# A change to a kernel

A Trainium2 kernel in raw Bass. Each change is traced through the code before it is run; then its result is given, and at the end why.

## The inputs

From the reference program:

~~~python
kernel_name = 'mk_adj_ffn_d1_adj_r2_beff75'
_drawn_inputs = setup_inputs
def setup_inputs(seed: int=0):
    np.random.seed(seed)
    _w = jnp.asarray
    def _rec_inputs():
        import jax
        import jax.numpy as jnp
        _gk = jax.random.key(seed)
        x = -0.0002928 + 1 * jax.random.normal(jax.random.fold_in(_gk, 1), (4096, 256), jnp.float32)
        _a = jax.random.bernoulli(jax.random.fold_in(_gk, 2), 0.000488281, (4096, 4096))
        _a = jnp.logical_or(_a, jnp.swapaxes(_a, -1, -2))
        _a = jnp.logical_or(_a, jnp.eye(4096, dtype=bool))
        _af = _a.astype(jnp.float32)
        _af = _af * jax.random.uniform(jax.random.fold_in(_gk, 3), (4096, 4096), jnp.float32, 0.05, 5.41998)
        adj = _af
        return (x, adj)
    x, adj = _rec_inputs()
    def _L0_gnn_setup():
        import jax, jax.numpy as jnp
        import numpy as np
        N = 4096
        D = 256
        EPS = 1e-12
        key = jax.random.key(seed)
        k1, k2 = jax.random.split(key)
        cur = jax.random.normal(k1, (N, D), dtype=jnp.float32)
        incidence_m = jax.random.normal(k2, (N, N), dtype=jnp.float32)
        return {'cur': cur, 'incidence_m': incidence_m}
    _L0_gnn_all = _L0_gnn_setup()
    _L0_gnn_in = {k: v for k, v in _L0_gnn_all.items() if k in ()}
    del _L0_gnn_all
    def _L0_ffn_setup():
        import jax, jax.numpy as jnp
        import numpy as np
        MAX_THRESHOLD = 0.25
        B, S, D, E = (8, 2048, 256, 8)
        key = jax.random.key(seed)
        ks = jax.random.split(key, 5)
        scale = 1.0 / np.sqrt(D)
        return {'inputs': jax.random.normal(ks[0], (B, S, D), dtype=jnp.float32), 'W_gate': jax.random.normal(ks[1], (D, E), dtype=jnp.float32) * scale, 'b_gate': jnp.zeros((E,), dtype=jnp.float32), 'W_thr': jax.random.normal(ks[2], (D, 1), dtype=jnp.float32) * scale, 'b_thr': jnp.zeros((1,), dtype=jnp.float32), 'W_exp': jax.random.normal(ks[3], (E, D, D), dtype=jnp.float32) * scale, 'b_exp': jnp.zeros((E, D), dtype=jnp.float32)}
    _L0_ffn_all = _L0_ffn_setup()
    _L0_ffn_in = {k: v for k, v in _L0_ffn_all.items() if k in ('W_gate', 'b_gate', 'W_thr', 'b_thr', 'W_exp', 'b_exp')}
    del _L0_ffn_all
    return {'x': x, 'adj': adj, 'L0_ffn_W_gate': _L0_ffn_in['W_gate'], 'L0_ffn_b_gate': _L0_ffn_in['b_gate'], 'L0_ffn_W_thr': _L0_ffn_in['W_thr'], 'L0_ffn_b_thr': _L0_ffn_in['b_thr'], 'L0_ffn_W_exp': _L0_ffn_in['W_exp'], 'L0_ffn_b_exp': _L0_ffn_in['b_exp']}
def setup_inputs(seed=0):
    import zlib
    import numpy as np
    out = dict(_drawn_inputs(seed))
    spreads = {'L0_ffn_b_gate': (0.0, 0.1), 'L0_ffn_b_exp': (0.0, 0.1)}
    factors = {}
    for name, (base, spread) in spreads.items():
        noise = np.random.default_rng([zlib.crc32(name.encode()), seed]).standard_normal(out[name].shape)
        drawn = base * np.exp(spread * noise) if base else spread * noise
        out[name] = jnp.asarray(drawn.astype(out[name].dtype))
    for name, factor in factors.items():
        out[name] = (out[name] * factor).astype(out[name].dtype)
    return out
~~~

## The kernel

This version passes the check below.

~~~python
from contextlib import ExitStack
import concourse.bass as bass
from concourse import mybir
F32 = mybir.dt.float32
F32R = mybir.dt.float32r
BF16 = mybir.dt.bfloat16
ALU = mybir.AluOpType
ACT = mybir.ActivationFunctionType
AX = mybir.AxisListType
P = 128
LN_EPS = 1e-5
NORM_EPS = 1e-12
MAX_THRESHOLD = 0.25
def program(nc, x, adj, w_gate, b_gate, w_thr, b_thr, w_exp, b_exp, out):
    N, D = x.shape
    E = w_exp.shape[0]
    DH = D // P
    R = 4
    ROWS = R * P
    G = N // ROWS
    J = N // P
    CB = 4
    C = J // CB
    CW = CB * P
    NE = E + 1
    NEP = E + 2
    XC = 8
    XS = 4
    XB = J // XC
    TP = 3
    WC = 4
    WE = DH * E // WC
    HL = 4
    AHEAD = 2
    PAIR = 2
    ITEMS = E // PAIR + 1
    BLOCK_SUMS = E + 1
    COUNT_STEPS = 2
    GATE_STEPS = 16
    SMALL_LOADS = 2 * R + 3
    BACK_AT = (9, 12)
    STAT_AT = 14
    NORMAL_AT = 17
    TURN_AT = (18, 21)
    GATE_AT = 23
    WEIGHT_AT = 28
    FIRST_ITEMS = 12
    NORMS_AFTER = 6
    INC_AFTER = (7, 8, 10, 11)
    TURN_AFTER = (9, 10)
    COUNT_AT = 6
    WEIGHT_SPLITS = (8, 9, 22, 24)
    EARLY = 2
    adj_rows = adj.rearrange("(g p r) c -> g p r c", p=P, r=R)
    x_rows = x.rearrange("(g p r) d -> g p r d", p=P, r=R)
    out_rows = out.rearrange("(g p r) d -> g p r d", p=P, r=R)
    x_blocks = x.rearrange("(k b p) d -> k p b d", p=P, b=XB)
    w_rows = w_exp.rearrange("e (h p) f -> h p e f", p=P)
    with ExitStack() as ctx:
        def sb(name, shape, dt=F32):
            return ctx.enter_context(nc.sbuf_tensor(name, shape, dt))
        def ps(name, shape):
            return ctx.enter_context(nc.psum_tensor(name, shape, F32))
        def sem(name):
            return ctx.enter_context(nc.semaphore(name))
        inc = sb("inc", [P, R, N])
        xn_hi = sb("xn_hi", [P, J, D], F32R)
        xn_lo = sb("xn_lo", [P, J, D], F32R)
        w_hi = sb("w_hi", [P, DH, E * D], F32R)
        w_lo = sb("w_lo", [P, DH, E * D], F32R)
        stage = sb("stage", [P, 2, XB * D])
        t_hi = sb("t_hi", [P, HL, ROWS], F32R)
        t_lo = sb("t_lo", [P, HL, ROWS], F32R)
        x_res = sb("x_res", [P, R, D])
        x1 = sb("x1", [P, R, D])
        x2_hi = sb("x2_hi", [P, DH, ROWS], F32R)
        x2_lo = sb("x2_lo", [P, DH, ROWS], F32R)
        signs = sb("signs", [P, 2, CW], BF16)
        ident = sb("ident", [P, P])
        minus_half = sb("minus_half", [P, XB])
        sign_bias = sb("sign_bias", [P, 1])
        half = sb("half", [P, R])
        sign_sum = sb("sign_sum", [P, R, C])
        sign_row = sb("sign_row", [P, R])
        count = sb("count", [P, R])
        root = sb("root", [P, R])
        norm = sb("norm", [P, R])
        degree_part = sb("degree_part", [P, R, C])
        degree = sb("degree", [P, R])
        inv_degree = sb("inv_degree", [P, R])
        stats0 = sb("stats0", [P, XB, 6])
        parts0 = sb("parts0", [P, 3, XB])
        mean0 = sb("mean0", [P, 2, XB])
        var0 = sb("var0", [P, 2, XB])
        rstd0 = sb("rstd0", [P, 2, XB])
        stats = sb("stats", [P, R, 6])
        parts = sb("parts", [P, 3, R])
        mean = sb("mean", [P, R])
        var = sb("var", [P, R])
        rstd = sb("rstd", [P, R])
        gate_raw = sb("gate_raw", [P, DH, NEP])
        gate_w = sb("gate_w", [P, DH, 2 * NEP], F32R)
        gate_bias = sb("gate_bias", [P, R, NE])
        bias_sb = sb("bias_sb", [E, D])
        logits = sb("logits", [P, R, NE])
        top = sb("top", [P, R])
        shifted = sb("shifted", [P, R, NE])
        expd = sb("expd", [P, R, NE])
        total = sb("total", [P, R])
        inv_total = sb("inv_total", [P, R])
        thr_den = sb("thr_den", [P, R])
        thr = sb("thr", [P, R])
        adapted = sb("adapted", [P, R, E])
        weight = sb("weight", [P, R, E])
        wsum = sb("wsum", [P, R])
        wsum1 = sb("wsum1", [P, R])
        inv_wsum = sb("inv_wsum", [P, R])
        weight_n = sb("weight_n", [P, R, E])
        agg_t = stage[:, 0, :]
        xn2 = stage[:, 1, :]
        weight_t = stage[0:E, 1, 0:ROWS]
        x_in = (stage[:, 0, :], stage[:, 1, :], x_res[:, :, :].rearrange("p r d -> p (r d)"),
                x1[:, :, :].rearrange("p r d -> p (r d)"))
        agg = [ps(f"agg{h}", [P, ROWS]) for h in range(DH)]
        tp = [ps(f"tp{k}", [P, ROWS]) for k in range(TP)]
        ffn = [ps(f"ffn{k}", [P, PAIR * D]) for k in range(2)]
        misc = ps("misc", [P, 512])
        gate_out = misc[:, 0:R * 2 * NEP].rearrange("p (r e) -> p r e", r=R)
        stage_landed = [sem(f"stage_landed{k}") for k in range(XS)]
        adj_landed = [sem(f"adj_landed{c}") for c in range(C)]
        x_res_landed = sem("x_res_landed")
        small_landed = sem("small_landed")
        stored = sem("stored")
        zeroed = sem("zeroed")
        consts_ready = sem("consts_ready")
        var0_ready = sem("var0_ready")
        rstd0_ready = sem("rstd0_ready")
        stats0_ready = sem("stats0_ready")
        merge0_step = sem("merge0_step")
        xn_ready = sem("xn_ready")
        xn_hi_ready = sem("xn_hi_ready")
        xn_lo_ready = sem("xn_lo_ready")
        w_hi_ready = sem("w_hi_ready")
        w_lo_ready = sem("w_lo_ready")
        counted = sem("counted")
        count_step = sem("count_step")
        root_ready = sem("root_ready")
        norm_ready = sem("norm_ready")
        scaled = sem("scaled")
        inc_ready = sem("inc_ready")
        transposed = sem("transposed")
        hi_ready = sem("hi_ready")
        lo_ready = sem("lo_ready")
        multiplied = sem("multiplied")
        degree_step = sem("degree_step")
        agg_out = sem("agg_out")
        agg_back = sem("agg_back")
        x1_ready = sem("x1_ready")
        stats_ready = sem("stats_ready")
        merge_step = sem("merge_step")
        var_ready = sem("var_ready")
        rstd_ready = sem("rstd_ready")
        xn2_ready = sem("xn2_ready")
        x2_turned = sem("x2_turned")
        x2_hi_ready = sem("x2_hi_ready")
        x2_lo_ready = sem("x2_lo_ready")
        gate_ready = sem("gate_ready")
        gate_step = sem("gate_step")
        exp_ready = sem("exp_ready")
        weight_turned = sem("weight_turned")
        weight_t_ready = sem("weight_t_ready")
        experts_ready = sem("experts_ready")
        combined = sem("combined")
        def after(g, per, n):
            return g * per + n
        def x_part(t, k):
            return t[:, k * XB:(k + 1) * XB, :]
        def w_part(t, k):
            h, e = divmod(k * WE, E)
            return t[:, h, e * D:(e + WE) * D]
        def passes(fn, engine):
            for first in range(2):
                fn(first, first)
            with engine.Fori(2, G - 1) as g:
                fn(g, None)
            fn(G - 1, G - 1)
        def has_experts(known):
            return known is None or known >= 2
        def chunk(c):
            return slice(c * CW, (c + 1) * CW)
        def sums(n):
            r, q = divmod(n, ITEMS)
            return r * BLOCK_SUMS + min((q + 1) * PAIR, E) + q // (ITEMS - 1)
        block = ctx.enter_context(nc.Block())
        @block.sync
        def _(sp):
            def load_adj(g, c):
                sp.dma_start(inc[:, :, chunk(c)], adj_rows[g, :, :, chunk(c)]).then_inc(adj_landed[c], 16)
            def load_x_res(g):
                sp.dma_start(x_res[:, :, :], x_rows[g]).then_inc(x_res_landed, 16)
            def store(g, half):
                sp.wait_ge(combined, after(g, R * BLOCK_SUMS, (2 * half + 2) * BLOCK_SUMS))
                sp.dma_start(out_rows[g, :, 2 * half:2 * half + 2, :],
                             x1[:, 2 * half:2 * half + 2, :]).then_inc(stored, 16)
            for k in range(XC):
                if k >= XS:
                    sp.wait_ge(xn_hi_ready, k - XS + 1)
                    sp.wait_ge(xn_lo_ready, k - XS + 1)
                sp.dma_start(x_in[k % XS].rearrange("p (b d) -> p b d", d=D), x_blocks[k]
                             ).then_inc(stage_landed[k % XS], 16)
                if k >= XS - 1:
                    load_adj(0, k - XS + 1)
            for c in range(XC - XS + 1, C):
                load_adj(0, c)
            sp.wait_ge(xn_hi_ready, XC)
            sp.wait_ge(xn_lo_ready, XC)
            load_x_res(0)
            for e in range(R):
                sp.dma_start(gate_bias[:, e, 0:E], b_gate.rearrange("(a e) -> a e", a=1).to_broadcast([P, E])
                             ).then_inc(small_landed, 16)
                sp.dma_start(gate_bias[:, e, E:NE], b_thr.rearrange("(a e) -> a e", a=1).to_broadcast([P, 1])
                             ).then_inc(small_landed, 16)
            sp.dma_start(bias_sb[:, :], b_exp).then_inc(small_landed, 16)
            sp.wait_ge(zeroed, 1)
            with nc.allow_non_contiguous_dma(reason="gate weights of a few bytes a row"):
                sp.dma_start(gate_raw[:, :, 0:E], w_gate.rearrange("(h p) e -> p h e", p=P)
                             ).then_inc(small_landed, 16)
                sp.dma_start(gate_raw[:, :, E:NE], w_thr.rearrange("(h p) e -> p h e", p=P)
                             ).then_inc(small_landed, 16)
            def load_weights(k):
                if k >= 2:
                    sp.wait_ge(w_hi_ready, k - 1)
                    sp.wait_ge(w_lo_ready, k - 1)
                h, e = divmod(k * WE, E)
                sp.dma_start(stage[:, k % 2, :].rearrange("p (e f) -> p e f", e=WE),
                             w_rows[h, :, e:e + WE, :]).then_inc(stage_landed[k % 2], 16)
            for k in range(2):
                load_weights(k)
            def group(g, known):
                if has_experts(known):
                    store(g - 2, 0)
                for c in range(C):
                    if known != G - 1:
                        sp.wait_ge(transposed, after(g, J, (c + 1) * CB))
                        load_adj(g + 1, c)
                    if c == 1 and has_experts(known):
                        store(g - 2, 1)
                    if c == C // 2 and known == 0:
                        for k in range(2, WC):
                            load_weights(k)
                    if c == C // 2 and known != 0:
                        sp.wait_ge(x1_ready, after(g - 1, R, R))
                        load_x_res(g)
            passes(group, sp)
            for g in (G - 2, G - 1):
                for half in range(2):
                    store(g, half)
            sp.wait_ge(stored, 16 * 2 * G)
        @block.gpsimd
        def _(pool):
            nc.gpsimd.memset(gate_raw[:, :, :], 0.0).then_inc(zeroed, 1)
            nc.gpsimd.memset(ident[:, :], 0.0).then_inc(zeroed, 1)
            nc.gpsimd.memset(minus_half[:, :], -0.5).then_inc(consts_ready, 1)
            nc.gpsimd.memset(half[:, :], 0.5).then_inc(consts_ready, 1)
            nc.gpsimd.memset(sign_bias[:, :], -2.0 ** -120).then_inc(consts_ready, 1)
            pool.wait_ge(zeroed, 2)
            nc.gpsimd.affine_select(out=ident[:, :], in_=ident[:, :], compare_op=ALU.not_equal, fill=1.0,
                                    base=0, pattern=[[-1, P]], channel_multiplier=1).then_inc(consts_ready, 1)
            pool.wait_ge(consts_ready, 4)
            def first_low(k):
                pool.wait_ge(xn_hi_ready, k + 1)
                nc.gpsimd.tensor_tensor(x_part(xn_lo, k), x_in[k % XS].rearrange("p (b d) -> p b d", d=D),
                                        x_part(xn_hi, k).bitcast(F32), ALU.subtract).then_inc(xn_lo_ready, 1)
            for k in range(XC):
                pool.wait_ge(var0_ready, k + 1)
                nc.gpsimd.tensor_tensor(rstd0[:, k % 2, :], var0[:, k % 2, :], minus_half[:, 0:XB], ALU.pow
                                        ).then_inc(rstd0_ready, 1)
                if k >= 1:
                    first_low(k - 1)
            first_low(XC - 1)
            def scale_rows(g, c, r):
                if c == 0 and r == 0:
                    pool.wait_ge(norm_ready, g + 1)
                    nc.gpsimd.tensor_tensor(inc[:, r, chunk(c)], inc[:, r, chunk(c)],
                                            norm[:, r:r + 1].to_broadcast([P, CW]), ALU.mult).then_inc(scaled, 1)
                else:
                    nc.gpsimd.tensor_scalar(inc[:, r, chunk(c)], inc[:, r, chunk(c)], norm[:, r:r + 1], 1.0,
                                            ALU.mult, ALU.mult).then_inc(scaled, 1)
            def group(g, known):
                pool.wait_ge(count_step, after(g, COUNT_STEPS, 2))
                nc.gpsimd.tensor_tensor(root[:, :], count[:, :], half[:, :], ALU.pow).then_inc(root_ready, 1)
                for c in range(C):
                    for r in range(R):
                        scale_rows(g, c, r)
                if known != 0:
                    inverse_deviation(g - 1)
            def inverse_deviation(g):
                pool.wait_ge(var_ready, g + 1)
                nc.gpsimd.tensor_tensor(rstd[:, :], var[:, :], minus_half[:, 0:R], ALU.pow
                                        ).then_inc(rstd_ready, 1)
            passes(group, pool)
            inverse_deviation(G - 1)
        @block.scalar
        def _(act):
            def count_rows(g, c, r):
                if r == 0:
                    act.wait_ge(adj_landed[c], after(g, 16, 16))
                if r % 2 == 0 and not (isinstance(g, int) and g * C + c + r == 0):
                    act.wait_ge(counted, after(g, R * C, c * R + r))
                nc.scalar.activation(signs[:, r % 2, :], inc[:, r, chunk(c)], ACT.Sign,
                                     bias=sign_bias[:, 0:1], scale=2.0 ** 100,
                                     accum_out=sign_sum[:, r, c:c + 1]).then_inc(counted, 1)
            def high(g, known, j):
                act.wait_ge(transposed, after(g, J, j + 1))
                if j >= HL:
                    act.wait_ge(multiplied, after(g, J, j - HL + 1))
                elif known != 0:
                    act.wait_ge(multiplied, after(g, J, j - HL + 1))
                nc.scalar.activation(t_hi[:, j % HL, :], tp[j % TP][:, :], ACT.Copy).then_inc(hi_ready, 1)
            def split_weights(k):
                act.wait_ge(stage_landed[k % 2], 16 * (XC // XS + k // 2 + 1))
                nc.scalar.activation(w_part(w_hi, k), stage[:, k % 2, :], ACT.Copy).then_inc(w_hi_ready, 1)
            def post(g, j):
                for h in range(DH):
                    if j == TURN_AT[h] + 1:
                        act.wait_ge(x2_turned, after(g, DH, h + 1))
                        nc.scalar.activation(x2_hi[:, h, :], misc[:, :], ACT.Copy).then_inc(x2_hi_ready, 1)
                if j == GATE_AT + 2:
                    act.wait_ge(gate_step, after(g, GATE_STEPS, 5))
                    nc.scalar.activation(expd[:, :, :], shifted[:, :, :], ACT.Exp).then_inc(exp_ready, 1)
                if j == WEIGHT_AT + 1:
                    act.wait_ge(weight_turned, g + 1)
                    nc.scalar.activation(weight_t, misc[0:E, :], ACT.Copy).then_inc(weight_t_ready, 1)
            act.wait_ge(consts_ready, 4)
            for k in range(XC):
                act.wait_ge(xn_ready, k + 1)
                nc.scalar.activation(x_part(xn_hi, k), x_in[k % XS].rearrange("p (b d) -> p b d", d=D),
                                     ACT.Copy).then_inc(xn_hi_ready, 1)
                if k >= 2:
                    for r in range(R):
                        count_rows(0, k - 2, r)
            for c in range(XC - 2, C):
                for r in range(R):
                    count_rows(0, c, r)
            def group(g, known):
                for j in range(AHEAD):
                    high(g, known, j)
                for j in range(J):
                    if j + AHEAD < J:
                        high(g, known, j + AHEAD)
                    n = j - COUNT_AT
                    if 0 <= n < (C - 2) * R and known != G - 1:
                        if n == 0:
                            act.wait_ge(count_step, after(g, COUNT_STEPS, 1))
                        count_rows(g + 1, n // R, n % R)
                    if known != 0:
                        post(g - 1, j)
                    if known == 0 and j in WEIGHT_SPLITS:
                        split_weights(WEIGHT_SPLITS.index(j))
                if known == 0:
                    act.wait_ge(small_landed, 16 * SMALL_LOADS)
                    nc.scalar.activation(gate_w[:, :, 0:NEP], gate_raw[:, :, :], ACT.Copy).then_inc(w_hi_ready, 1)
                if known != G - 1:
                    for r in range(R):
                        count_rows(g + 1, C - 2, r)
                act.wait_ge(multiplied, after(g, J, J))
                for h in range(DH):
                    if known != 0 and h == 0:
                        act.wait_ge(agg_back, after(g - 1, 2, 2))
                    nc.scalar.activation(agg_t[:, h * ROWS:(h + 1) * ROWS], agg[h][:, :], ACT.Copy
                                         ).then_inc(agg_out, 1)
                if known != G - 1:
                    for r in range(R):
                        count_rows(g + 1, C - 1, r)
            passes(group, act)
            for j in range(J):
                post(G - 1, j)
        @block.vector
        def _(dve):
            def low(g, j):
                dve.wait_ge(hi_ready, after(g, J, j + 1))
                nc.vector.tensor_tensor(t_lo[:, j % HL, :], tp[j % TP][:, :], t_hi[:, j % HL, :].bitcast(F32),
                                        ALU.subtract).then_inc(lo_ready, 1)
            def norms(g):
                dve.wait_ge(counted, after(g, R * C, R * C))
                nc.vector.tensor_reduce(sign_row[:, :], sign_sum[:, :, :], AX.X, ALU.add).then_inc(count_step, 1)
                dve.wait_ge(count_step, after(g, COUNT_STEPS, 1))
                nc.vector.tensor_scalar(count[:, :], sign_row[:, :], float(N), 0.5, ALU.add, ALU.mult
                                        ).then_inc(count_step, 1)
                dve.wait_ge(root_ready, g + 1)
                nc.vector.tensor_scalar(norm[:, :], root[:, :], NORM_EPS, None, ALU.max).then_inc(norm_ready, 1)
            def make_inc(g, c, r):
                dve.wait_ge(scaled, after(g, R * C, c * R + r + 1))
                part = inc[:, r, chunk(c)]
                nc.vector.scalar_tensor_tensor(part, part, 0.0, part, ALU.is_gt, ALU.add,
                                               accum_out=degree_part[:, r, c:c + 1]).then_inc(inc_ready, 1)
            def degrees(g):
                dve.wait_ge(inc_ready, after(g, R * C, R * C))
                nc.vector.tensor_reduce(degree[:, :], degree_part[:, :, :], AX.X, ALU.add).then_inc(degree_step, 1)
                dve.wait_ge(degree_step, after(g, 2, 1))
                nc.vector.reciprocal(inv_degree[:, :], degree[:, :]).then_inc(degree_step, 1)
            def merge(st, mean_out, var_out, tmp, step, done, var_done):
                m0, q0, m1, q1 = (st[:, :, n] for n in (1, 2, 4, 5))
                nc.vector.tensor_tensor(tmp[:, 0, :], m0, m1, ALU.add).then_inc(done, 1)
                nc.vector.tensor_tensor(tmp[:, 1, :], m0, m1, ALU.subtract).then_inc(done, 1)
                nc.vector.tensor_tensor(tmp[:, 2, :], q0, q1, ALU.add).then_inc(done, 1)
                step(1)
                nc.vector.tensor_scalar(mean_out, tmp[:, 0, :], 0.5, None, ALU.mult)
                step(2)
                nc.vector.scalar_tensor_tensor(tmp[:, 1, :], tmp[:, 1, :], 0.25, tmp[:, 1, :], ALU.mult, ALU.mult
                                               ).then_inc(done, 1)
                step(3)
                nc.vector.tensor_scalar(tmp[:, 2, :], tmp[:, 2, :], 1.0 / D, LN_EPS, ALU.mult, ALU.add
                                        ).then_inc(done, 1)
                step(5)
                nc.vector.tensor_tensor(var_out, tmp[:, 1, :], tmp[:, 2, :], ALU.add).then_inc(var_done, 1)
            def add_aggregate(g, r):
                if r % 2 == 0:
                    dve.wait_ge(agg_back, after(g, 2, r // 2 + 1))
                if r == 0:
                    dve.wait_ge(x_res_landed, after(g, 16, 16))
                    if not (isinstance(g, int) and g == 0):
                        dve.wait_ge(stored, after(g, 32, 0))
                    dve.wait_ge(degree_step, after(g, 2, 2))
                nc.vector.scalar_tensor_tensor(x1[:, r, :], misc[:, (r % 2) * D:(r % 2 + 1) * D],
                                               inv_degree[:, r:r + 1], x_res[:, r, :], ALU.mult, ALU.add
                                               ).then_inc(x1_ready, 1)
            def statistics(g):
                for r in range(R):
                    dve.wait_ge(x1_ready, after(g, R, r + 1))
                    nc.vector.bn_stats(stats[:, r, :], x1[:, r, :]).then_inc(stats_ready, 1)
                dve.wait_ge(stats_ready, after(g, R, R))
                merge(stats, mean[:, :], var[:, :], parts, lambda n: dve.wait_ge(merge_step, after(g, 5, n)), merge_step, var_ready)
            def normalise(g):
                dve.wait_ge(rstd_ready, g + 1)
                for r in range(R):
                    nc.vector.tensor_scalar(xn2[:, r * D:(r + 1) * D], x1[:, r, :], mean[:, r:r + 1], rstd[:, r:r + 1],
                                            ALU.subtract, ALU.mult).then_inc(xn2_ready, 1)
            def turn_low(g, h):
                dve.wait_ge(x2_hi_ready, after(g, DH, h + 1))
                nc.vector.tensor_tensor(x2_lo[:, h, :], misc[:, :], x2_hi[:, h, :].bitcast(F32), ALU.subtract
                                        ).then_inc(x2_lo_ready, 1)
            wide = lambda a: a[:, :].unsqueeze(2).to_broadcast([P, R, E])
            def gate_exponents(g):
                def step(n):
                    dve.wait_ge(gate_step, after(g, GATE_STEPS, n))
                dve.wait_ge(gate_ready, g + 1)
                nc.vector.tensor_tensor(logits[:, :, :], gate_out[:, :, 0:NE], gate_bias[:, :, :], ALU.add
                                        ).then_inc(gate_step, 1)
                step(1)
                nc.vector.tensor_tensor(logits[:, :, :], gate_out[:, :, NEP:NEP + NE], logits[:, :, :], ALU.add
                                        ).then_inc(gate_step, 1)
                step(2)
                nc.vector.tensor_reduce(top[:, :], logits[:, :, 0:E], AX.X, ALU.max).then_inc(gate_step, 1)
                nc.vector.tensor_scalar(shifted[:, :, E:NE], logits[:, :, E:NE], -1.0, None, ALU.mult
                                        ).then_inc(gate_step, 1)
                step(3)
                nc.vector.tensor_tensor(shifted[:, :, 0:E], logits[:, :, 0:E], wide(top), ALU.subtract
                                        ).then_inc(gate_step, 1)
            def gate_weights(g):
                def step(n):
                    dve.wait_ge(gate_step, after(g, GATE_STEPS, n))
                dve.wait_ge(exp_ready, g + 1)
                nc.vector.tensor_reduce(total[:, :], expd[:, :, 0:E], AX.X, ALU.add).then_inc(gate_step, 1)
                nc.vector.tensor_scalar(thr_den[:, :], expd[:, :, E], 1.0, None, ALU.add).then_inc(gate_step, 1)
                step(6)
                nc.vector.reciprocal(inv_total[:, :], total[:, :]).then_inc(gate_step, 1)
                step(7)
                nc.vector.reciprocal(thr[:, :], thr_den[:, :]).then_inc(gate_step, 1)
                step(8)
                nc.vector.tensor_tensor(adapted[:, :, :], expd[:, :, 0:E], wide(inv_total), ALU.mult
                                        ).then_inc(gate_step, 1)
                step(10)
                nc.vector.scalar_tensor_tensor(adapted[:, :, :], wide(thr), -MAX_THRESHOLD, adapted[:, :, :],
                                               ALU.mult, ALU.add).then_inc(gate_step, 1)
                step(11)
                nc.vector.scalar_tensor_tensor(weight[:, :, :], adapted[:, :, :], 0.0, adapted[:, :, :],
                                               ALU.is_ge, ALU.mult).then_inc(gate_step, 1)
                step(12)
                nc.vector.tensor_reduce(wsum[:, :], weight[:, :, :], AX.X, ALU.add).then_inc(gate_step, 1)
                step(13)
                nc.vector.scalar_tensor_tensor(wsum1[:, :], wsum[:, :], 0.0, wsum[:, :], ALU.is_equal, ALU.add
                                               ).then_inc(gate_step, 1)
                step(14)
                nc.vector.reciprocal(inv_wsum[:, :], wsum1[:, :]).then_inc(gate_step, 1)
                step(15)
                nc.vector.tensor_tensor(weight_n[:, :, :], weight[:, :, :], wide(inv_wsum), ALU.mult
                                        ).then_inc(gate_step, 1)
            def combine(g, n, acc):
                r, q = divmod(n, ITEMS)
                dve.wait_ge(experts_ready, after(g, R * ITEMS, n + 1))
                bank = ffn[n % 2]
                if q < ITEMS - 1:
                    for i in range(PAIR):
                        e = q * PAIR + i
                        if e > 0:
                            dve.wait_ge(combined, after(g, R * BLOCK_SUMS, r * BLOCK_SUMS + e))
                        nc.vector.scalar_tensor_tensor(acc[:, r, :], bank[:, i * D:(i + 1) * D],
                                                       weight_n[:, r, e:e + 1], acc[:, r, :],
                                                       ALU.mult, ALU.add).then_inc(combined, 1)
                else:
                    dve.wait_ge(combined, after(g, R * BLOCK_SUMS, r * BLOCK_SUMS + E))
                    nc.vector.tensor_tensor(acc[:, r, :], bank[:, 0:D], acc[:, r, :], ALU.add
                                            ).then_inc(combined, 1)
            def post(g, j):
                for n in range(2):
                    if j == BACK_AT[n] + 1:
                        add_aggregate(g, 2 * n)
                        add_aggregate(g, 2 * n + 1)
                if j == STAT_AT:
                    statistics(g)
                if j == NORMAL_AT:
                    normalise(g)
                for h in range(DH):
                    if j == TURN_AT[h] + 1:
                        turn_low(g, h)
                if j == GATE_AT + 1:
                    gate_exponents(g)
                if j == GATE_AT + 3:
                    gate_weights(g)
            dve.wait_ge(consts_ready, 4)
            def first_statistics(k):
                xs = x_in[k % XS].rearrange("p (b d) -> p b d", d=D)
                dve.wait_ge(stage_landed[k % XS], 16 * (k // XS + 1))
                for b in range(XB):
                    nc.vector.bn_stats(stats0[:, b, :], xs[:, b, :]).then_inc(stats0_ready, 1)
                dve.wait_ge(stats0_ready, (k + 1) * XB)
                merge(stats0, mean0[:, k % 2, :], var0[:, k % 2, :], parts0,
                      lambda n: dve.wait_ge(merge0_step, 5 * k + n), merge0_step, var0_ready)
            def first_normalise(k):
                xs = x_in[k % XS].rearrange("p (b d) -> p b d", d=D)
                dve.wait_ge(rstd0_ready, k + 1)
                for b in range(XB):
                    last = nc.vector.tensor_scalar(xs[:, b, :], xs[:, b, :], mean0[:, k % 2, b:b + 1],
                                                   rstd0[:, k % 2, b:b + 1], ALU.subtract, ALU.mult)
                last.then_inc(xn_ready, 1)
            first_statistics(0)
            for k in range(1, XC):
                first_statistics(k)
                first_normalise(k - 1)
            first_normalise(XC - 1)
            def group(g, known):
                for n in range(FIRST_ITEMS):
                    if has_experts(known):
                        combine(g - 2, n, x1)
                    if n == NORMS_AFTER:
                        norms(g)
                    if n in INC_AFTER:
                        part = INC_AFTER.index(n)
                        for r in range(R // 2):
                            make_inc(g, part // 2, part % 2 * R // 2 + r)
                    if n in TURN_AFTER:
                        low(g, TURN_AFTER.index(n))
                for j in range(J):
                    if j + AHEAD < J:
                        low(g, j + AHEAD)
                    c, r = EARLY + j // R, j % R
                    if c < C:
                        make_inc(g, c, r)
                    if has_experts(known) and FIRST_ITEMS + j < R * ITEMS:
                        combine(g - 2, FIRST_ITEMS + j, x1)
                    if known != 0:
                        post(g - 1, j)
                    if known == 0 and j in WEIGHT_SPLITS:
                        k = WEIGHT_SPLITS.index(j)
                        dve.wait_ge(w_hi_ready, k + 1)
                        nc.vector.tensor_tensor(w_part(w_lo, k), stage[:, k % 2, :], w_part(w_hi, k).bitcast(F32),
                                                ALU.subtract).then_inc(w_lo_ready, 1)
                if known == 0:
                    dve.wait_ge(w_hi_ready, WC + 1)
                    nc.vector.tensor_tensor(gate_w[:, :, NEP:2 * NEP], gate_raw[:, :, :],
                                            gate_w[:, :, 0:NEP].bitcast(F32), ALU.subtract).then_inc(w_lo_ready, 1)
                degrees(g)
            passes(group, dve)
            for n in range(R * ITEMS):
                combine(G - 2, n, x1)
            for j in range(J):
                post(G - 1, j)
            for n in range(R * ITEMS):
                combine(G - 1, n, x1)
        @block.tensor
        def _(pe):
            def turn(g, j):
                if j % CB == 0:
                    pe.wait_ge(inc_ready, after(g, R * C, (j // CB + 1) * R))
                for r in range(R):
                    mm = nc.tensor.transpose(tp[j % TP][:, r * P:(r + 1) * P], inc[:, r, j * P:(j + 1) * P],
                                             ident[:, :])
                mm.then_inc(transposed, 1)
            def multiply(g, known, j):
                pe.wait_ge(lo_ready, after(g, J, j + 1))
                if j == 0 and known != 0:
                    pe.wait_ge(agg_out, after(g - 1, DH, DH))
                for h in range(DH):
                    f = slice(h * P, (h + 1) * P)
                    parts = ((xn_lo, t_hi), (xn_hi, t_lo), (xn_hi, t_hi))
                    for n, (a, b) in enumerate(parts):
                        mm = nc.tensor.matmul(agg[h][:, :], a[:, j, f], b[:, j % HL, :],
                                              start=(j == 0 and n == 0), stop=(j == J - 1 and n == len(parts) - 1))
                mm.then_inc(multiplied, 1)
            def experts(g, n):
                r, q = divmod(n, ITEMS)
                rows = slice(r * P, (r + 1) * P)
                if n >= 2:
                    pe.wait_ge(combined, after(g, R * BLOCK_SUMS, sums(n - 2)))
                bank = ffn[n % 2]
                if q < ITEMS - 1:
                    cols = slice(q * PAIR * D, (q + 1) * PAIR * D)
                    parts = [(a, b, h) for h in range(DH)
                             for a, b in ((x2_lo, w_hi), (x2_hi, w_lo), (x2_hi, w_hi))]
                    for i, (a, b, h) in enumerate(parts):
                        mm = nc.tensor.matmul(bank[:, :], a[:, h, rows], b[:, h, cols],
                                              start=(i == 0), stop=(i == len(parts) - 1))
                else:
                    if r == 0:
                        pe.wait_ge(weight_t_ready, g + 1)
                    mm = nc.tensor.matmul(bank[:, 0:D], weight_t[:, rows], bias_sb[:, :], start=True, stop=True)
                mm.then_inc(experts_ready, 1)
            def post(g, j):
                for n in range(2):
                    if j == BACK_AT[n]:
                        pe.wait_ge(agg_out, after(g, DH, DH))
                        if n == 1:
                            pe.wait_ge(x1_ready, after(g, R, 2))
                        for r in (2 * n, 2 * n + 1):
                            for h in range(DH):
                                col = (r % 2) * D + h * P
                                mm = nc.tensor.transpose(misc[:, col:col + P],
                                                         agg_t[:, h * ROWS + r * P:h * ROWS + (r + 1) * P], ident[:, :])
                        mm.then_inc(agg_back, 1)
                for h in range(DH):
                    if j == TURN_AT[h]:
                        if h == 0:
                            pe.wait_ge(xn2_ready, after(g, R, R))
                        else:
                            pe.wait_ge(x2_lo_ready, after(g, DH, h))
                        for r in range(R):
                            mm = nc.tensor.transpose(misc[:, r * P:(r + 1) * P],
                                                     xn2[:, r * D + h * P:r * D + (h + 1) * P], ident[:, :])
                        mm.then_inc(x2_turned, 1)
                if j == GATE_AT:
                    pe.wait_ge(x2_lo_ready, after(g, DH, DH))
                    parts = [(a, gate_w, h) for h in range(DH) for a in (x2_lo, x2_hi)]
                    for r in range(R):
                        for i, (a, b, h) in enumerate(parts):
                            mm = nc.tensor.matmul(gate_out[:, r, :], a[:, h, r * P:(r + 1) * P], b[:, h, :],
                                                  start=(i == 0), stop=(i == len(parts) - 1))
                    mm.then_inc(gate_ready, 1)
                if j == WEIGHT_AT:
                    pe.wait_ge(gate_step, after(g, GATE_STEPS, GATE_STEPS))
                    for r in range(R):
                        mm = nc.tensor.transpose(misc[0:E, r * P:(r + 1) * P], weight_n[:, r, :], ident[:, :])
                    mm.then_inc(weight_turned, 1)
            pe.wait_ge(consts_ready, 4)
            pe.wait_ge(xn_lo_ready, XC)
            def group(g, known):
                if known == 1:
                    pe.wait_ge(w_lo_ready, WC + 1)
                    pe.wait_ge(small_landed, 16 * SMALL_LOADS)
                for n in range(FIRST_ITEMS):
                    if has_experts(known):
                        experts(g - 2, n)
                    if n in TURN_AFTER:
                        turn(g, TURN_AFTER.index(n))
                for j in range(J):
                    if j + AHEAD < J:
                        turn(g, j + AHEAD)
                    multiply(g, known, j)
                    if has_experts(known) and FIRST_ITEMS + j < R * ITEMS:
                        experts(g - 2, FIRST_ITEMS + j)
                    if known != 0:
                        post(g - 1, j)
            passes(group, pe)
            for n in range(R * ITEMS):
                experts(G - 2, n)
            for j in range(J):
                post(G - 1, j)
            for n in range(R * ITEMS):
                experts(G - 1, n)
_INS = ['x', 'adj', 'L0_ffn_W_gate', 'L0_ffn_b_gate', 'L0_ffn_W_thr', 'L0_ffn_b_thr', 'L0_ffn_W_exp', 'L0_ffn_b_exp']
_OUTS = [((4096, 256), 'float32')]
def kernel(**inputs):
    import numpy as _np
    import concourse.bacc as _bacc
    from concourse import mybir as _mybir
    from concourse.bass_utils import run_bass_kernel_spmd as _run
    nc = _bacc.Bacc("TRN2", target_bir_lowering=False, num_devices=1)
    arrays, args = {}, []
    for name in _INS:
        a = _np.ascontiguousarray(inputs[name])
        arrays[f"in_{name}_dram"] = a
        args.append(nc.dram_tensor(f"in_{name}_dram", a.shape, _mybir.dt.from_np(a.dtype), kind="ExternalInput").ap())
    for i, (shape, dtype) in enumerate(_OUTS):
        dt = _mybir.dt.from_np(_np.dtype(dtype))
        args.append(nc.dram_tensor(f"out_{i}_dram", shape, dt, kind="ExternalOutput").ap())
    program(nc, *args)
    r = _run(nc, [arrays], core_ids=[0])
    return r.results[0]["out_0_dram"]
~~~

## The check

Each version is built for the chip and then run in the instruction-level simulator with its race detector on. The run must end, and the outputs must be finite and agree with the reference within bounds. A version can fail by a data race, a semaphore race, a deadlock, NaN or inf, wrong values, a read of memory that it has not written, or a refusal by the build. The simulator fills memory that was never written with NaN and refuses most reads of bytes that still belong to an earlier tile. The race detector takes semaphore waits and drains, with what follows from them, as order. Queue order serves between TensorE's matmuls and transposes, except in the row-tile case below; on another engine it does not order a compute instruction's write after an earlier compute instruction's read, whatever the distance. It also counts as data races, when nothing orders them, two engines on one PSUM bank and 32-partition quadrant, reads included; two matmuls from different row tiles of one tiling mode into one bank and quadrant; and two Pool instructions in which different Q7 cores both read or both write the same 16 partitions, the cores being counted from each operand's start partition. A wait on an engine's compute instruction covers its earlier compute instructions. Most reads of SBUF or PSUM bytes last written under another tensor's name are refused, padding included.

## Change 1, to the kernel above

~~~diff
--- before.py
+++ after.py
@@ -27,9 +27,10 @@
     XC = 8
     XS = 4
     XB = J // XC
-    TP = 3
+    TP = 2
     WC = 4
     WE = DH * E // WC
+    FB = 3
     HL = 4
     AHEAD = 2
     PAIR = 2
@@ -41,13 +42,13 @@
     BACK_AT = (9, 12)
     STAT_AT = 14
     NORMAL_AT = 17
-    TURN_AT = (18, 21)
-    GATE_AT = 23
-    WEIGHT_AT = 28
+    TURN_AT = (20, 23)
+    GATE_AT = 25
+    WEIGHT_AT = 30
     FIRST_ITEMS = 12
-    NORMS_AFTER = 6
-    INC_AFTER = (7, 8, 10, 11)
-    TURN_AFTER = (9, 10)
+    NORMS_AFTER = 3
+    INC_AFTER = (5, 6, 7, 9)
+    TURN_AFTER = (8, 10)
     COUNT_AT = 6
     WEIGHT_SPLITS = (8, 9, 22, 24)
     EARLY = 2
@@ -123,7 +124,7 @@
                 x1[:, :, :].rearrange("p r d -> p (r d)"))
         agg = [ps(f"agg{h}", [P, ROWS]) for h in range(DH)]
         tp = [ps(f"tp{k}", [P, ROWS]) for k in range(TP)]
-        ffn = [ps(f"ffn{k}", [P, PAIR * D]) for k in range(2)]
+        ffn = [ps(f"ffn{k}", [P, PAIR * D]) for k in range(FB)]
         misc = ps("misc", [P, 512])
         gate_out = misc[:, 0:R * 2 * NEP].rearrange("p (r e) -> p r e", r=R)
         stage_landed = [sem(f"stage_landed{k}") for k in range(XS)]
@@ -489,7 +490,7 @@
             def combine(g, n, acc):
                 r, q = divmod(n, ITEMS)
                 dve.wait_ge(experts_ready, after(g, R * ITEMS, n + 1))
-                bank = ffn[n % 2]
+                bank = ffn[n % FB]
                 if q < ITEMS - 1:
                     for i in range(PAIR):
                         e = q * PAIR + i
@@ -601,9 +602,9 @@
             def experts(g, n):
                 r, q = divmod(n, ITEMS)
                 rows = slice(r * P, (r + 1) * P)
-                if n >= 2:
-                    pe.wait_ge(combined, after(g, R * BLOCK_SUMS, sums(n - 2)))
-                bank = ffn[n % 2]
+                if n >= FB:
+                    pe.wait_ge(combined, after(g, R * BLOCK_SUMS, sums(n - FB)))
+                bank = ffn[n % FB]
                 if q < ITEMS - 1:
                     cols = slice(q * PAIR * D, (q + 1) * PAIR * D)
                     parts = [(a, b, h) for h in range(DH)
~~~

### Trace

1. The diff, hunk by hunk.
   - Constants: `TP` goes from 3 to 2, so one PSUM tensor of `tp` goes away. `FB = 3` is new.
   - Schedule: `TURN_AT` becomes (20, 23), `GATE_AT` 25, `WEIGHT_AT` 30, `NORMS_AFTER` 3, `INC_AFTER` (5, 6, 7, 9), `TURN_AFTER` (8, 10).
   - `ffn` gets `FB` tensors.
   - `combine` picks `ffn[n % FB]`.
   - `experts` waits from `n >= FB` on `sums(n - FB)` and picks `ffn[n % FB]`.
   - `AHEAD = 2` and `HL = 4` stay.

2. PSUM space. `agg` takes 2 tensors, `tp` 2, `ffn` 3 and `misc` 1, each 512 fp32 per partition, which is 2 KiB or one bank. The total is 8 banks; the PSUM page gives 8 per partition. It fits exactly.

3. The `tp` ring with 2 slots. The writer is PE: `turn(g, j)` transposes into `tp[j % TP]`, then `mm.then_inc(transposed, 1)`. The readers are ScalarE in `high` (`tp[j % TP]` into `t_hi`, `hi_ready`) and VectorE in `low` (`tp[j % TP]` minus `t_hi`, `lo_ready`). The only wait inside `turn` is `if j % CB == 0: pe.wait_ge(inc_ready, ...)`. Reuse of a slot therefore depends on where `multiply` waits: `pe.wait_ge(lo_ready, after(g, J, j + 1))`.
   Question: when `turn(g, j + 2)` is issued, has PE waited for the `low` that last read its slot?

4. First trips by hand, g = 0, where no experts run. In the `FIRST_ITEMS` loop PE issues `turn(0, 0)` at n = 8, waiting for `inc_ready` 4, and writes `tp[0]`. At n = 10 it issues `turn(0, 1)` into `tp[1]` with no wait, since 1 % 4 is not 0. Then the `j` loop at j = 0 runs `turn(g, j + AHEAD)` = `turn(0, 2)` first. 2 % 4 is not 0, so there is no wait, and 2 % 2 = 0, so it writes `tp[0]`. Only after that comes `multiply(0, known, 0)` with its wait for `lo_ready` 1.
   PE thus issues the transposes of block 2 into `tp[0]` with only `inc_ready` 4 behind it. That count comes from `make_inc` of chunk 0, which VectorE does before `low(0, 0)`. Meanwhile `high(0, known, 0)` waits for `transposed` 1 and reads `tp[0]`, and `low(0, 0)` waits for `hi_ready` 1 and reads it too. Neither read precedes the write by any wait.

5. The same trip under the old value. With three slots `turn(0, 2)` wrote `tp[2]`, unused so far, and `turn(0, 3)` at j = 1 wrote `tp[0]` after `multiply(0, 0)` had waited for `lo_ready` 1. In general `turn(j + 2)` took the slot of j - 1, whose `low` had been awaited by `multiply(j - 1)`. With two slots it takes the slot of j, whose `low` is awaited one call later. The distance of the ring is one short.

6. Could another wait cover it? In a middle trip, j = 10 of a group, `turn(12)` waits for `inc_ready` 16. VectorE makes chunk 3 in trips j = 4 to 7 (`EARLY + j // R`), before `low(10)` in trip 8, so even the waiting turns do not cover `low(j)`. In trip j = 7, `turn(9)` writes `tp[1]`, 9 % 4 = 1, no wait; the last `lo_ready` seen is 7 (`multiply(6)`), while block 7 in `tp[1]` needs 8. In trip j = 29, `turn(31)` writes `tp[1]` with `lo_ready` 29 seen, while block 29 needs 30. `experts` waits on `combined` between trips only for g >= 2, so in g = 0 nothing else stands between. The overlap is not closed.

7. The kind of fault. A TensorE write of `tp[0]` and reads of `tp[0]` by ScalarE and VectorE are unordered. They share the same bank and all four quadrants. The Trainium skill's PSUM page says hardware neither arbitrates nor stalls two engines on one bank and quadrant: it raises a collision, and reads come back wrong. The check counts this as a data race. In time, PE would follow `turn(0, 1)` at once with `turn(0, 2)`, while `high(0)` has only just been released. If `turn(0, 2)` landed first, `t_hi` would also hold block 2 in place of block 0.

8. The `ffn` ring with three banks. For n = 3, `experts` waits for `sums(0)`: r = 0, q = 0, min(2, 8) = 2, which is the `combined` count after item 0, and item 0 was the last on bank 0. For n = 19 (bank 1) it waits for `sums(16)`: r = 3, q = 1, 27 + 4 = 31, the end of item 16 on bank 1. Across groups, items 0, 1, 2 wait for nothing and take the banks of the previous group's items 18, 19, 17. VectorE does those by j = 7, before `low(31)`, which `multiply(29)` to `multiply(31)` await. In the tail, `post(G - 1, ...)` waits on `gate_step`, which VectorE raises after its last `combine(G - 2, ...)`. This ring holds.

9. Moved first items. `norms` at 3 precedes `make_inc` at 5, 6, 7, 9. Parts 0 and 1 give chunk 0, so `turn` at 8 finds `inc_ready` 4 reachable; parts 2 and 3 give chunk 1 by 9, before `turn(4)` at j = 2. `norms` needs `counted` from ScalarE's counts in the previous pass, which do not wait on this pass's PE. VectorE at `combine` n = 8 needs expert 8, which PE issues before `turn(0)`. No cycle appears.

10. Moved post steps. PE transposes at 20 and 23, gate at 25, weights at 30. ScalarE reads at 21, 24, 27, 31; VectorE at 21, 24, 26, 28. All stay below J = 32, so none is skipped. The `misc` handoffs keep their semaphores: `x2_lo_ready` before the second turn and before the gate, `gate_step` 16 before `WEIGHT_AT`. At j = 27 ScalarE waits for `gate_step` 5 from VectorE's trip 26, whose `low(28)` needs `high(28)` from ScalarE's trip 26. No cycle.

11. Weighing. The ring `tp` is met first, in the first group at `turn(0, 2)`, and it is unordered on every schedule because no wait stands between. Nothing in steps 2, 8, 9 or 10 refuses the build or blocks the run earlier. The forecast is a data race on `tp[0]` between PE's transposes and the ScalarE and VectorE reads of block 0.

Verdict before the run: it fails with a data race (chance of passing: 2 in 100).

### Result

The version failed with a data race.

~~~text
PsumBankConflict: PSUM bank conflict (core 0): Activation READ(tp0) and the earlier PE WRITE(tp0) both use PSUM bank 2, partitions 0-31, and nothing orders them: the earlier instruction is PE instruction #12 and engine Activation is only synchronized with PE instructions through #4.
Prior Instruction I-2902 :  PE Matmult out=[dt.float32@tp0_set+384:[[512, 128], [1, 128]]] in=[dt.float32@ident_set:[[128, 128], [1, 128]], dt.float32@inc_set+12544:[[16384, 128], [1, 128]]] start_tensor_calc=True stop_tensor_calc=True is_transpose=True tile_size=(128, 128) tile_position=(0, 0)  update:S[transposed]++1
Current Instruction I-535 : ACT Activation wait:S[transposed]>=1 out=[dt.float32r@t_hi_set:[[2048, 128], [1, 512]]] in=[dt.float32@tp0_set:[[512, 128], [1, 512]], 0, 1, 0] func=ActivationFunctionType.Copy  update:S[hi_ready]++1
~~~

## Trying a fix

Steps 4 and 5 found this. In the message, Activation's read of `tp0`, released by `transposed` 1 and ordered only through PE instruction #4, meets the write by #12, the last transpose of `turn(0, 2)`. That turn needs the `lo_ready` count of its slot's previous block.

~~~diff
--- before.py
+++ after.py
@@ -583,4 +583,6 @@
         def _(pe):
             def turn(g, j):
+                if j >= TP:
+                    pe.wait_ge(lo_ready, after(g, J, j - TP + 1))
                 if j % CB == 0:
                     pe.wait_ge(inc_ready, after(g, R * C, (j // CB + 1) * R))
~~~

`turn(g, j + 2)` now waits for `lo_ready` of block j, and `low` itself waits for `high`, so both reads precede the write. Turns 0 and 1 follow the last multiplies of the previous group. The new risk is a cycle, but `multiply(g, j)` already awaited the same count just afterwards, and neither `high` nor `low` of block j needs block j + 2. A second fault in the moved schedule remains possible. Chance of passing: 90 in 100.

The patched version passed the check.

The run confirms that the wait on `lo_ready` cures the fault under the check; the patched version was not run on a chip. It keeps the whole change, and no hunk was tested alone. It gives up one overlap: the transposes of block j + 2 can no longer be issued while `low` of block j is pending. For j below 30, `multiply` now repeats a wait just made; it is still needed for blocks 30 and 31.

## Why change 1 failed

A slot of a ring may be rewritten only once all reads of its old contents are ordered before the write. Here the fault comes from the order of calls: PE issues `turn(g, j + AHEAD)` before `multiply(g, known, j)`, which held the only wait on `lo_ready`.

Before the change `TP` was one more than `AHEAD`, and that spare slot was the protection.

A chip would be exposed to the same fault (not run), since no wait holds the write back there either: the PSUM page says that colliding readers mostly get wrong data.

The trace in hindsight. Steps 3 to 6 decided it. The message names the write with ScalarE's read; VectorE's read of the same slot is the other half, not named.

One slip, in step 8: "before `low(31)`, which `multiply(29)` to `multiply(31)` await". `low(31)` raises `lo_ready` to 32 within the group, which of these `multiply(31)` alone awaits; `multiply(29)` awaits 30. The ring still holds, since VectorE finishes item 19 at j = 7.

The patched version keeps three `ffn` banks and the moved first items and post steps, so steps 8, 9 and 10 are settled together as far as the check goes.

To carry over. When a ring of tiles is made shorter, recount it against the lookahead: with a lookahead equal to the slot count, a write issued before the consumer's wait can land in a slot still being read, so a wait that covers the slot's last reads has to come before the write.
